# A change to a kernel

A Trainium2 kernel in raw Bass. Each change is traced through the code before it is run; then its result is given, and at the end why.

## The inputs

The reference program's inputs, by name, type and shape:

~~~text
x: float32 [3125, 128]
src: int32 [53125]
dst: int32 [53125]
L0_gnn_W: float32 [128, 128]
L0_gnn_b: float32 [128]
L0_gnn_gamma: float32 [128]
L0_gnn_beta: float32 [128]
L1_gnn_gcn_w: float32 [128, 128]
L1_gnn_gcn_b: float32 [128]
L1_gnn_gat_w: float32 [128, 256]
L1_gnn_att_src: float32 [2, 128]
L1_gnn_att_dst: float32 [2, 128]
L1_gnn_gat_b: float32 [128]
L1_gnn_ln_gamma: float32 [128]
L1_gnn_ln_beta: float32 [128]
L2_gnn_W: float32 [5, 256, 256]
L2_gnn_w_ih: float32 [768, 256]
L2_gnn_w_hh: float32 [768, 256]
L2_gnn_b_ih: float32 [768]
L2_gnn_b_hh: float32 [768]
L2_gnn_l0_w: float32 [256, 384]
L2_gnn_l0_b: float32 [256]
L2_gnn_l1_w: float32 [128, 256]
L2_gnn_l1_b: float32 [128]
L3_gnn_W_map: float32 [128, 128]
L3_gnn_b_map: float32 [128]
L3_gnn_W1: float32 [128, 64]
L3_gnn_att_src1: float32 [8, 8]
L3_gnn_att_dst1: float32 [8, 8]
L3_gnn_b1: float32 [64]
L3_gnn_W2: float32 [64, 128]
L3_gnn_att_src2: float32 [1, 128]
L3_gnn_att_dst2: float32 [1, 128]
L3_gnn_b2: float32 [128]
~~~

## The kernel

This version passes the check below. Parts that the changes do not touch are left out, as marked.

~~~python
from contextlib import ExitStack
import numpy as np
import concourse.bass as bass
from concourse import mybir
F32 = mybir.dt.float32
BF16 = mybir.dt.bfloat16
I32 = mybir.dt.int32
F16 = mybir.dt.float16
ALU = mybir.AluOpType
ACT = mybir.ActivationFunctionType
AX = mybir.AxisListType
P = 128
N = 3125
E = 53125
D = 128
NT = -(-N // P)
NP = NT * P
# ... lines 18 to 21 left out
ER = ET * P // EPR
ETR = EPR // P
REAL = ET + NT - 1
KJ = 8
KP = 59
STEPS = KP * KJ
HEADS = 8
ROWS = 64 + HEADS
# ... lines 30 to 32 left out
NEG = 0.2
EPS = 1e-5
S2 = 256
LAYERS = 5
W = 16
NW = 196
ND = NW * W
ROW = NT * W
# ... lines 41 to 45 left out
BP = BK * BJ
# ... lines 47 to 55 left out
GT = 3
NGC = 8
assert REAL % EG == 0 and REAL % 4 == 0 and ER * EPR == ET * P and REAL - KP < STEPS - KP < REAL
assert ND >= N and BP > BSTEPS and NMC * MC == ND and 2 * HALF == BP
class Chain:
    def __init__(self, nc, name):
        self.nc, self.name = nc, name
        self.done = nc.alloc_semaphore(name + "_done")
# ... lines 64 to 69 left out
    def together(self):
        return _Together(self)
# ... lines 72 to 75 left out
    def op(self, engine, build):
        self._queue(engine, build, 0)
# ... lines 78 to 102 left out
            def _(e):
                emit(e, queues["p"])
            @block.tensor
            def _(e):
                emit(e, queues["t"])
            @block.vector
            def _(e):
                emit(e, queues["v"])
            @block.scalar
            def _(e):
                emit(e, queues["a"])
            @block.sync
            def _(e):
                emit(e, queues["s"])
                for c in chains:
                    wait(e, c, c.counts, (0, 0, 0))
# ... lines 119 to 127 left out
def grid(ap, at, rows, width, pitch=EPR):
    return bass.AP(ap.tensor, ap.offset + at, [[pitch, rows], [1, width]])
def half_way(lo, hi):
    return lo + 4 * ((hi - lo + 4) // 8)
def over_nodes(ap, nt=NT):
    return ap.unsqueeze(1).to_broadcast([ap.shape[0], nt, ap.shape[1]])
def over_features(ap, w):
    return ap.unsqueeze(2).to_broadcast([ap.shape[0], ap.shape[1], w])
class EdgeTables:
    def __init__(self, k, st, ps):
        nc = k.nc
        self.k, self.ps = k, ps
        sb = lambda name, shape, dt=F32: k.sb("tables_" + name, shape, dt, st)
# ... lines 141 to 145 left out
        self.reached = sb("reached", [ER, ETR, STEPS], BF16)
# ... lines 147 to 158 left out
        (self.drawn, self.loaded, self.made, self.stored, self.counted, self.fetched, self.kept, self.turned, self.taken,
         self.placed, self.ended) = (
            nc.alloc_semaphore("tables_" + n) for n in (
                "drawn", "loaded", "made", "stored", "counted", "fetched", "kept", "turned", "taken", "placed", "ended"))
    def gpsimd(self, e):
        small = dict(allow_small_or_imprecise_dtypes=True)
# ... lines 165 to 191 left out
        k, ps, made = self.k, self.ps, self.made
# ... lines 193 to 256 left out
        k, ps = self.k, self.ps
# ... lines 258 to 267 left out
        at = slice(KP - 1, (KJ - 1) * KP, KP)
        e.scalar_tensor_tensor(k.last[:, at], k.valid[:, at], self.tail[:, 0:1], k.last[:, at], ALU.mult, ALU.max)
    def scalar_steps(self, e):
        k, ps = self.k, self.ps
# ... lines 272 to 276 left out
        ps = self.ps
# ... lines 278 to 285 left out
    def tensor_turn(self, e):
        ps, ident = self.ps, self.k.ident
# ... lines 288 to 296 left out
class Kernel:
# ... lines 298 to 300 left out
        self.count = 0
# ... lines 302 to 304 left out
    def sb(self, what, shape, dt=F32, stack=None, side=None):
        return (stack or self.stack).enter_context(self.nc.sbuf_tensor(self.name(what), shape, dt, side=side))
    def far(self, what, shape, dt=F32, stack=None):
        return self.sb(what, shape, dt, stack, "right")
    def dram(self, what, shape, dt=F32):
        return self.nc.dram_tensor(self.name(what), shape, dt, kind="Internal").ap()
    def psum(self, stack, shape=(P, 8, 512)):
        return stack.enter_context(self.nc.psum_tensor(self.name("psum"), list(shape), F32))
    def constants(self):
        sb = self.sb
        self.ident = sb("ident", [P, P])
        self.iota = sb("iota", [P, P])
        self.pidx = sb("pidx", [P, 1])
        self.ones = sb("ones", [P, P])
        self.live = sb("live", [P, P])
        self.dinv = sb("dinv", [P, NT])
        self.x = sb("x", [P, NT, D])
        self.row_scratch = self.dram("row_scratch", [STEPS * P], BF16)
        self.edge_scratch = self.dram("edge_scratch", [ET, 4 * P])
        c = self.c = Chain(self.nc, "c")
        self.lanes = ((Chain(self.nc, "low"), 0, SPLIT), (Chain(self.nc, "high"), SPLIT, NT))
        with c.together():
            c.op("p", lambda e: e.memset(self.ident[:], 0.0))
# ... lines 328 to 334 left out
        with c.together():
            c.op("p", lambda e: e.affine_select(out=self.ident[:], in_=self.ident[:], compare_op=ALU.not_equal,
                                                fill=1.0, base=0, pattern=[[-1, P]], channel_multiplier=1))
# ... lines 338 to 344 stand in the diff
        self.fold_1, self.fold_b = far("fold_1", [P, ROWS + HEADS]), far("fold_b", [P, ROWS + HEADS])
        self.out_r, self.tab_r = far("edge_out_r", [1, STEPS], I32), far("edge_tab_r", [1, STEPS], I32)
        self.floor, self.minus = far("edge_floor", [P, STEPS]), far("edge_minus", [P, STEPS])
        self.src_idx = far("src_idx", [P, STEPS], I32)
        self.valid = far("valid", [P, STEPS])
        self.last = far("last", [P, STEPS])
# ... lines 351 to 354 left out
    def adjacency(self, h, own, parts, norms):
        nc = self.nc
        self.adj = self.dram("adj", [P, NW + SPARE, ROW], F16)
        st = ExitStack()
# ... lines 359 to 362 left out
        tile_i, before = self.sb("node_tile", [P, NT], I32, st), self.sb("node_before", [P, NT], F32, st)
        scale, shift = self.sb("scale", [P, NT], F32, st), self.sb("shift", [P, NT], F32, st)
        dst_rows = self.dram("dst_rows", [NS, SE])
        iota_hot, iota_low = self.sb("iota_hot", [P, ROW], F16, st), self.sb("iota_low", [P, P], F16, st)
        ps = self.psum(st)
# ... lines 368 to 380 left out
    def adjacency_tables(self, ps, keyt, lowt, keep_r, dest_r, seam_r, iota_hot, iota_low, nodes, norm, fold, first_w):
        nc = self.nc
        st = ExitStack()
        sb = lambda *a: self.sb(*a, stack=st)
# ... lines 385 to 392 left out
        reached = sb("reached", [ER, 2, BP], BF16)
# ... lines 394 to 402 left out
        (loaded, stored, fetched, counted, made, turned, taken) = (nc.alloc_semaphore("pairs_" + n) for n in (
            "loaded", "stored", "fetched", "counted", "made", "turned", "taken"))
        drawn, nodes_in = nc.alloc_semaphore("pairs_drawn"), nc.alloc_semaphore("nodes_in")
        node, node_tile, before, dst_rows = nodes
        scale, shift = norm
# ... lines 408 to 413 left out
        numbered, spread, compared, tiled, normed, rooted, listed = (nc.alloc_semaphore("nodes_" + n) for n in (
            "numbered", "spread", "compared", "tiled", "normed", "rooted", "listed"))
        flat = ps[:].rearrange("p b n -> p (b n)")
        with nc.Block() as block:
            @block.gpsimd
            def _(e):
                small = dict(allow_small_or_imprecise_dtypes=True)
                e.iota(tile_no[:], [[1, 2]], base=0, channel_multiplier=2, **small)
                e.iota(step_row[:], [[1, BP]], base=0, channel_multiplier=0, **small)
                e.iota(step_c[:], [[BK, BJ]], base=0, channel_multiplier=1, **small)
                e.iota(hot_f[:], [[P, NT], [WORD, W]], base=0, channel_multiplier=0, **small)
                e.iota(spare_r[:], [[0, -(-BP // SPARE)], [1, SPARE]], base=NW, channel_multiplier=0, **small).then_inc(drawn, 1)
                e.iota(node_row[:], [[1, NP]], base=0, channel_multiplier=0, **small)
                e.iota(node[:], [[P, NT]], base=0, channel_multiplier=1, **small).then_inc(numbered, 1)
                e.wait_ge(made, 7)
                e.wait_ge(stored, 16)
                for j in range(BJ):
                    e.indirect_dma_start(out=rows[:, j, :], out_offset=None, in_=table,
                                         in_offset=bass.IndirectOffsetOnAxis(ap=tile_i[:, j:j + 1], axis=0)
                                         ).then_inc(fetched, 16)
# ... lines 434 to 538 left out
            def _(e):
                e.wait_ge(made, 15)
                e.copy(low_f[:], low_i[:]).then_inc(taken, 1)
                e.wait_ge(turned, 1)
                e.copy(lowt[:], ps[:, 4:6, 0:BP])
                e.wait_ge(normed, 4)
                e.sqrt(scale[:], scale[:]).then_inc(rooted, 1)
# ... lines 546 to 573 left out
    def adjacency_counts(self, ps, keyt, lowt, keep_r, dest_r, seam_r, iota_hot, iota_low, nodes, norm, fold, h, first_w, own,
                         parts, norms):
        nc = self.nc
        st = ExitStack()
# ... lines 578 to 588 left out
        node, node_tile, before, dst_rows = nodes
        scale, shift = norm
        near = self.sb("node_near", [P, NT, SE], F32, st)
        less = self.sb("node_less", [P, DG, SE], BF16, st)
        until, after = self.sb("node_until", [P, NT], F32, st), self.sb("node_after", [P, NT], F32, st)
        step_on = self.sb("node_step_on", [P, 2, P], F32, st)
        brought, under, summed, ended, moved, degree = (nc.alloc_semaphore("degree_" + n) for n in (
# ... lines 596 to 601 left out
        hw_made, hw_taken, rooted, norm_kept, norm_in = (nc.alloc_semaphore("first_" + n) for n in (
            "made", "taken", "rooted", "norm_kept", "norm_in"))
        hw_at = {240 + 11 * n: n for n in range(14)}
        group = lambda n: range(n // 2 * 4, min(NT, n // 2 * 4 + 4))
        folds, kept = nc.alloc_semaphore("fold_made"), nc.alloc_semaphore("fold_kept")
# ... lines 607 to 610 left out
            def _(e):
                for t in range(NT):
                    e.indirect_dma_start(out=near[:, t, :], out_offset=None, in_=dst_rows,
                                         in_offset=bass.IndirectOffsetOnAxis(ap=node_tile[:, t:t + 1], axis=0)
                                         ).then_inc(brought, 16)
# ... lines 616 to 793 left out
        st = ExitStack()
        ps = self.psum(st)
        cols = self.sb("gcn_adj", [P, 2, MC // W, ROW], F16, st)
        sums = self.sb("gcn_sums", [P, NP], F32, st)
        ident_h = self.sb("gcn_ident", [P, P], F16, st)
        moments, mean = self.sb("gcn_moments", [P, NGC, 6], F32, st), self.sb("gcn_mean", [P, 2], F32, st)
        vec = self.sb("gcn_vec", [P, 3], F32, st)
        scale, shift = self.sb("gcn_scale", [P, 1], F32, st), self.sb("gcn_shift", [P, 1], F32, st)
        gamma, beta, bias = (vec[:, i:i + 1] for i in range(3))
        near, far, agg, taken, own_in, seen, normed, rooted, eased, turned, added, given, also = (
            nc.alloc_semaphore("first_" + n) for n in (
                "near", "far", "agg", "taken_sums", "own_in", "seen", "normed", "root", "eased", "turned", "added", "given", "also"))
        loaded = [nc.alloc_semaphore(f"first_loaded{s}") for s in range(2)]
# ... lines 807 to 812 left out
            def _(e):
                for c, (lo, hi) in enumerate(spans):
                    if c >= 2:
                        e.wait_ge(agg, c - 1)
                    e.dma_start(cols[:, c % 2, 0:(hi - lo) // W, :], self.adj[:, lo // W:hi // W, :]).then_inc(loaded[c % 2], 16)
                    if c == 1:
                        for i, n in enumerate(("gamma", "beta", "b")):
                            e.dma_start(vec[:, i:i + 1], self.ins["L0_gnn_" + n].rearrange("(p a) -> p a", a=1)).then_inc(given, 16)
                        n = load(e, also)
                e.wait_ge(also, 16 * n)
            @block.scalar
            def _(e):
                for n in range(NT // grp):
                    at = slice(n * grp, (n + 1) * grp)
                    e.wait_ge(far, n + 1)
                    e.copy(parts[:, at, 1, :], own[:, at, :]).then_inc(near, 1)
                e.wait_ge(normed, 2)
                e.sqrt(scale[:], scale[:]).then_inc(rooted, 1)
                e.wait_ge(normed, 6)
                for q, (t0, t1) in enumerate(pieces):
                    at = slice(t0 * P, min(t1 * P, ND))
                    e.activation(sums[:, at], sums[:, at], ACT.Relu, scale=scale[:, 0:1], bias=shift[:, 0:1]).then_inc(eased, 1)
            @block.vector
            def _(e):
                def add_own(c):
                    e.wait_ge(loaded[c % 2], 16 * (c // 2) + 16)
                    for i, (t, p) in enumerate(tiles[c]):
                        at = cols[:, c % 2, 8 * i:8 * i + p // W, t * W:(t + 1) * W]
                        inst = e.tensor_tensor(at, at, ident_h[:, 0:p].rearrange("p (w n) -> p w n", n=W), ALU.add)
                    inst.then_inc(own_in, 1)
# ... lines 843 to 919 left out
        st = ExitStack()
        bias, gamma, beta = rows
        ps = self.psum(st)
        cols = self.sb("gcn_adj", [P, 2, MC // W, ROW], F16, st)
        sums = self.sb("gcn_sums", [P, 2, MC], F32, st)
        ident_h = self.sb("gcn_ident", [P, P], F16, st)
        stats, both = self.sb("gcn_stats", [P, NT, 6], F32, st), self.sb("gcn_both", [P, NT, 2], F32, st)
        scale, shift = self.sb("gcn_scale", [P, NT], F32, st), self.sb("gcn_shift", [P, NT], F32, st)
        near, far, agg, summed, turned, own_in, begun, steps, rooted, eased, back, kept = (
            nc.alloc_semaphore("second_" + n) for n in (
                "near", "far", "agg", "summed", "turned", "own_in", "begun", "steps", "rooted", "eased", "back", "kept"))
        loaded = [nc.alloc_semaphore(f"second_loaded{s}") for s in range(2)]
# ... lines 932 to 935 left out
            def _(e):
                for c, (lo, hi) in enumerate(spans):
                    if c >= 2:
                        e.wait_ge(agg, c - 1)
                    e.dma_start(cols[:, c % 2, 0:(hi - lo) // W, :], self.adj[:, lo // W:hi // W, :]).then_inc(loaded[c % 2], 16)
# ... lines 941 to 973 left out
                def add_own(c):
                    e.wait_ge(loaded[c % 2], 16 * (c // 2) + 16)
                    for i, (t, p) in enumerate(tiles[c]):
                        at = cols[:, c % 2, 8 * i:8 * i + p // W, t * W:(t + 1) * W]
                        inst = e.tensor_tensor(at, at, ident_h[:, 0:p].rearrange("p (w n) -> p w n", n=W), ALU.add)
                    inst.then_inc(own_in, 1)
# ... lines 980 to 1065 left out
    def run_lanes(self, *others):
        (low, _, _), (high, _, _) = self.lanes
        low.run(high, *others)
    def to_features(self, ps, h, ht, width=D):
        flat = ps[:].rearrange("p b n -> p (b n)")
        for c, lo, hi in self.lanes:
# ... lines 1072 to 1082 left out
    def layer_norm(self, st, x, d, gamma=None, beta=None, taken=None):
        stats = taken if taken is not None else self.sb("stats", [P, NT, 6], F32, st)
        both = self.sb("mean_var", [P, NT, 2], F32, st)
        scale, shift = self.sb("scale", [P, NT], F32, st), self.sb("shift", [P, NT], F32, st)
        for c, lo, hi in self.lanes:
# ... lines 1088 to 1115 left out
    def row(self, name, st, parts=P):
# ... lines 1117 to 1141 left out
        st = ExitStack()
# ... lines 1143 to 1147 left out
        ps = self.psum(st)
        inner = ExitStack()
        h, first = self.sb("h3", [P, NT, D], F32, inner), self.sb("first3", [P, NP], F32, inner)
        flat = ps[:].rearrange("p b n -> p (b n)")
        self.layer_norm(inner, self.x[:], h[:])
        self.to_features(ps, h, first)
        for lane, lo, hi in self.lanes:
            at = slice(lo, hi)
            def product(e, lo=lo, hi=hi):
                for t in range(lo, hi):
                    last = e.matmul(flat[:, t * P:t * P + ROWS + HEADS], first[:, t * P:(t + 1) * P], self.fold_1[:],
                                    start=True, stop=True)
                return last
# ... lines 1161 to 1172 left out
        heads = hx[:, :, 0:64].rearrange("p t (h c) -> p t h c", h=HEADS)
        for lane, lo, hi in self.lanes:
# ... lines 1175 to 1181 left out
    def edge_chunks(self, ps, table, acc, ad, high, tab):
        nc = self.nc
        st = ExitStack()
        floor, minus, out_r, tab_r = self.floor, self.minus, self.out_r, self.tab_r
        begun = nc.alloc_semaphore("edge_begun")
# ... lines 1187 to 1208 left out
        flat = ps[:].rearrange("p b n -> p (b n)")
# ... lines 1210 to 1215 left out
        size = [min(KP, REAL - c * KP) for c in range(KJ)]
        steps = lambda c: slice(c * KP, c * KP + size[c])
        per_step = lambda t: t.unsqueeze(2).to_broadcast([P, t.shape[1], HEADS])
        per_node = lambda t: t.unsqueeze(2).to_broadcast([P, NT, HEADS])
        channels = lambda t: t.unsqueeze(3).to_broadcast([P, t.shape[1], HEADS, 8])
        by_head = lambda t: t.rearrange("p s (h c) -> p s h c", h=HEADS)
        with nc.Block() as block:
            @block.gpsimd
            def _(e):
                for c in range(KJ):
                    if c >= 2:
                        e.wait_ge(summed, c - 1)
                    for s in range(size[c]):
                        k = c * KP + s
                        e.indirect_dma_start(out=rows[:, c % 2, s, 0:ROWS], out_offset=None, in_=table,
                                             in_offset=bass.IndirectOffsetOnAxis(ap=self.src_idx[:, k:k + 1], axis=0)
                                             ).then_inc(fetched[c % 2], 16)
            @block.sync
            def _(e):
                for g in range(groups):
                    if g >= 2:
                        e.wait_ge(hots_t, g - 1)
                    of = self.row_scratch[g * EG * P:(g + 1) * EG * P]
                    e.dma_start(place[:, g % 2, :], of.partition_broadcast(P)).then_inc(placed[g % 2], 16)
# ... lines 1240 to 1388 left out
            def _(e):
# ... lines 1390 to 1394 left out
                for c in range(KJ):
# ... lines 1396 to 1441 left out
                    mm.then_inc(summed, 1)
                for r in out_regs + tab_regs:
                    e.free_register(r)
        nc.clear_and_free_semaphores([
            hots_t, products, added, masks, logits, lines, first, ends_up, ends_in, carries, carries_up, carries_in, second,
            peaks, peaks_up, tops, falls, weights, filled, marks, scaled, offs, hots, zeroed, summed, taken, present, larger,
            rising, eased, joined, begun] + placed + fetched)
        st.close()
# ... lines 1450 to 1456 stand in the diff
        node_a = self.sb("gat_node_a", [P, NT, 2, heads], F32, st)
        q, as2, as8 = (self.sb("gat_" + n, [P, NT, heads], F32, st) for n in ("q", "as2", "as8"))
        wide_d = self.sb("gat_wide_d", [kdim, heads, P], F32, st)
# ... lines 1460 to 1528 stand in the diff
        tiles = [[(t, min(P, hi - t * P)) for t in range(lo // P, -(-hi // P))] for lo, hi in span]
        wide, nt = 4 * P, 4
        total = heads * NT
# ... lines 1532 to 1537 left out
        ad_rows = self.sb("gat_ad_rows", [P, heads, ND], F32, st)
# ... lines 1539 to 1543 left out
        peak = self.sb("gat_peak", [P, heads, nt], F32, st)
        r2 = self.sb("gat_r2", [P, heads, nt], F32, st)
        r2_parts = self.sb("gat_r2_parts", [P, nt, heads, 3], BF16, st)
# ... lines 1547 to 1555 stand in the diff
        dst = node_a[:, :, 1, :].rearrange("p t h -> p h t")
        width = lambda u: span[u][1] - span[u][0]
        items = 9 + heads
# ... lines 1559 to 1567 left out
        turn_at = {first_after(u) + 2 * h: (u, h) for u in range(1, nu) for h in range(heads)}
        def out_at(s, i):
            return 2 * (s % 2) + i // 3, (i % 3) * (D + 1)
        def runs(u):
            full = sum(p == P for t, p in tiles[u])
            return [(0, full, P)] + [(i, i + 1, p) for i, (t, p) in enumerate(tiles[u]) if p < P]
        with nc.Block() as block:
            @block.sync
            def _(e):
                for u, (lo, hi) in enumerate(span):
                    if u >= ring:
                        e.wait_ge(weighed, (u - ring + 1) * total)
                    e.dma_start(cols[:, u % ring, 0:(hi - lo) // W, :], self.adj[:, lo // W:hi // W, :]).then_inc(loaded[u % ring], 16)
                if load:
                    load(e, also)
            @block.vector
            def _(e):
                def add_own(u):
                    e.wait_ge(loaded[u % ring], 16 * (u // ring) + 16)
                    for i, (t, p) in enumerate(tiles[u]):
                        at = cols[:, u % ring, 8 * i:8 * i + p // W, t * W:(t + 1) * W]
                        inst = e.tensor_tensor(at, at, ident_h[:, 0:p].rearrange("p (w n) -> p w n", n=W), ALU.add)
                    inst.then_inc(own, 1)
                def highest(u, j):
                    hi, h = divmod(j, heads)
                    two = j % 2
                    at = acc[:, u % 2, two, 0:width(u)]
# ... lines 1595 to 1602 stand in the diff
                        e.tensor_scalar(on, of, q[:, hi, h:h + 1], None, ALU.min).then_inc(most, 1)
                    else:
                        e.wait_ge(most, u * ends + j - 1)
                        e.scalar_tensor_tensor(on, of, q[:, hi, h:h + 1], on, ALU.min, ALU.max).then_inc(most, 1)
                    if heads == 1 and j == total - 1:
                        e.wait_ge(most, u * ends + total)
                        e.tensor_tensor(acc[:, u % 2, 0, 0:width(u)], acc[:, u % 2, 0, 0:width(u)],
                                        acc[:, u % 2, 1, 0:width(u)], ALU.max).then_inc(most, 1)
                def settle(u, n):
# ... lines 1612 to 1615 left out
                    if n < heads:
                        e.wait_ge(turned, u * heads + n + 1)
# ... lines 1618 to 1640 left out
                def weigh(g):
# ... lines 1642 to 1646 left out
                    e.scalar_tensor_tensor(on(pair, g % 2), on(above, g % 3), 1e30, cols[:, u % ring, 0:width(u) // W, hi * W:(hi + 1) * W],
                                           ALU.min, ALU.mult).then_inc(weighed, 1)
                def keep(s):
                    u, h = divmod(s, heads)
                    e.wait_ge(summed, (s + 1) * NT)
                    if s >= 2:
                        e.wait_ge(kept, s - 1)
# ... lines 1654 to 1656 left out
                    inst.then_inc(inverse, 1)
                    if h == 0:
                        return
                    e.wait_ge(inverse, s + 1)
                    e.wait_ge(kept, s)
                    for i, (t, p) in enumerate(tiles[u]):
                        b, a = out_at(s, i)
# ... lines 1664 to 1677 stand in the diff
                    settle(0, n)
                e.wait_ge(widened, heads * nu)
                e.memset(y[:, NT - 1, :], 0.0)
# ... lines 1681 to 1692 left out
            @block.scalar
            def _(e):
                def relu(g):
# ... lines 1696 to 1704 stand in the diff
                                 scale=1.0 - NEG).then_inc(relus, 1)
                def exp(g):
                    u, h, hi = g // total, g % total // NT, g % NT
                    e.wait_ge(lowered, g + 1)
                    if g >= 3:
                        e.wait_ge(weighed, g - 2)
                    e.activation(above[:, g % 3, 0:width(u)], ps[:, 4 + g % 3, 0:width(u)], ACT.Exp,
                                 bias=as2[:, hi, h:h + 1]).then_inc(exps, 1)
                def narrow(u):
                    w = width(u)
                    e.wait_ge(spread, u + 1)
                    if u >= 2:
                        e.wait_ge(lowered, (u - 1) * total)
                    inst = e.copy(r2_rows[:, u % 2, 0:w], ps[0:3 * heads, 7, 0:w])
                    inst.then_inc(rowed, 1)
                def keep(s):
                    u = s // heads
                    e.wait_ge(inverse, s + 1)
                    for i, (t, p) in enumerate(tiles[u]):
# ... lines 1724 to 1734 stand in the diff
                for g in range(every):
                    if g + 2 < every:
                        relu(g + 2)
# ... lines 1738 to 1745 left out
            def _(e):
                def turn(u, h):
                    e.wait_ge(most, (u + 1) * ends)
# ... lines 1749 to 1761 left out
                def lower(g):
                    u, h, hi = g // total, g % total // NT, g % NT
                    if hi == 0:
                        e.wait_ge(rowed, u + 1)
                    e.wait_ge(relus, g + 1)
                    e.matmul(ps[:, 4 + g % 3, 0:width(u)], pick[:, h, :], r2_rows[:, u % 2, 0:width(u)], start=False, stop=False,
                             skip_group_check=True).then_inc(lowered, 1)
                def total_of(g):
                    s, hi = divmod(g, NT)
                    u, h = divmod(s, heads)
                    e.wait_ge(weighed, g + 1)
                    if hi == 0 and s >= 2:
                        e.wait_ge(kept, s - 1)
                    for i, (t, p) in enumerate(tiles[u]):
                        b, a = out_at(s, i)
# ... lines 1777 to 1792 stand in the diff
                lower(0)
                lower(1)
                for g in range(every):
# ... lines 1796 to 1816 stand in the diff
        w1, stats = self.sb("w1_gcn", [P, D], F32, inner), self.sb("stats1", [P, NT, 6], F32, inner)
        att, prod = self.sb("att", [P, 2, 2 * D], F32, inner), self.sb("prod", [P, 2, 2, D], F32, inner)
        h = self.sb("h0", [P, NT, D], F32, inner)
# ... lines 1820 to 1823 left out
        def load(e, done):
# ... lines 1825 to 1834 left out
        by_feature = self.sb("ht", [P, NP], F32, turn)
        ps = self.psum(turn)
        flat = ps[:].rearrange("p b n -> p (b n)")
# ... lines 1838 to 1840 left out
        for lane, lo, hi in self.lanes:
            at = slice(lo, hi)
            def product(e, lo=lo, hi=hi):
                for t in range(lo, hi):
                    last = e.matmul(by_node[:, t, :], by_feature[:, t * P:(t + 1) * P], w1[:], start=True, stop=True)
                return last
# ... lines 1847 to 1850 left out
        def weights(e, done):
# ... lines 1852 to 1854 left out
            e.wait_ge(done, 2)
            e.tensor_reduce(wa[:], prod[:], AX.X, ALU.add)
# ... lines 1857 to 1863 stand in the diff
        self.whh = self.far("whh", [P, 2, 3 * S2], F32, self.gated_stack)
        self.bih, self.bhh = (self.far(n, [P, 6], F32, self.gated_stack) for n in ("bih", "bhh"))
        def finish(y):
            last = ExitStack()
# ... lines 1868 to 1877 left out
        def load(e, done):
# ... lines 1879 to 1886 left out
    def gated_layer(self):
        nc, c = self.nc, self.c
        st = ExitStack()
# ... lines 1890 to 1912 left out
        ps = self.psum(loop)
        flat = ps[:].rearrange("p b n -> p (b n)")
# ... lines 1915 to 1925 left out
        for lane, lo, hi in self.lanes:
            at, live = slice(lo, hi), slice(lo * P, min(hi * P, ND))
            def turn(e, lo=lo, hi=hi):
                for t in range(lo, hi):
                    last = e.transpose(flat[:, t * P:(t + 1) * P], h[:, t, :], self.ident[:])
# ... lines 1931 to 1950 left out
        ps = self.psum(mlp)
        y1 = self.sb("y1", [P, 2, ND], F32, mlp)
        y2 = self.sb("y2", [P, ND], F32, mlp)
        made, taken, turned, x_in, rest, given, gave, folds, got = (nc.alloc_semaphore("mlp_" + n) for n in (
# ... lines 1955 to 1962 left out
        def weights(e):
# ... lines 1964 to 1981 left out
        flat = ps[:].rearrange("p b n -> p (b n)")
        added = nc.alloc_semaphore("mlp_added")
# ... lines 1984 to 1986 left out
            def _(e):
                edges.gpsimd(e)
            @block.sync
            def _(e):
                edges.sync_loads(e)
                for t, v in ((wm[:], ins["L3_gnn_W_map"]), (w1[:, 0, :], ins["L3_gnn_W1"]), (self.w2[:], ins["L3_gnn_W2"]),
                             (bm[:], ins["L3_gnn_b_map"].rearrange("(p a) -> p a", a=1))):
                    e.dma_start(t, v).then_inc(rest, 16)
                for t, n in ((att1, 1), (att2, 2)):
                    for j, way in enumerate(("src", "dst")):
                        e.dma_start(t[:, j, :], line(ins[f"L3_gnn_att_{way}{n}"]).partition_broadcast(t.shape[0])).then_inc(rest, 16)
                for t, v in ((self.row_1, ins["L3_gnn_b1"]), (self.row_2, ins["L3_gnn_b2"])):
                    e.dma_start(t[:], line(v).partition_broadcast(P)).then_inc(rest, 16)
                e.dma_start(flat_x, away[0, :, :]).then_inc(x_in, 16)
                edges.sync_stores(e)
# ... lines 2002 to 2031 left out
            def _(e):
                for n, (w, m, sources, out, bias) in enumerate(stages):
                    for q in range(NMC):
                        e.wait_ge(made, n * NMC + q + 1)
                        e.activation(out[:, q * MC:(q + 1) * MC], ps[:, q, 0:MC], ACT.Relu, bias=bias).then_inc(taken, 1)
                edges.scalar_steps(e)
            @block.vector
            def _(e):
                edges.vector_rows(e, weights)
                e.wait_ge(x_in, 16)
                for t0, t1, p in ((0, 8, P), (8, 16, P), (16, NT - 1, P), (NT - 1, NT, ND - (NT - 1) * P)):
                    e.wait_ge(turned, t1)
                    inst = e.tensor_tensor(flat_x[0:p, t0 * P:t1 * P], flat_x[0:p, t0 * P:t1 * P], flat[0:p, t0 * P:t1 * P],
                                           ALU.add)
                inst.then_inc(added, 1)
                edges.vector_steps(e)
        mlp.close()
        st.close()
    def gated_steps(self, ps, state, parts, brz, cols, folded, work, load_dense):
        nc = self.nc
        st = ExitStack()
        most = max(min(GT * P * (c + 1), ND) - GT * P * c if c < NGC - 1 else ND - GT * P * c for c in range(NGC))
# ... lines 2054 to 2060 left out
        agg, summed, made, reset, update, tanhs, steps, turned, part, spare, weights = (
            nc.alloc_semaphore("gates_" + w) for w in (
                "agg", "summed", "made", "reset", "update", "tanh", "steps", "turned", "part", "left", "weights"))
        loaded = [nc.alloc_semaphore(f"gates_loaded{b}") for b in range(2)]
        last = LAYERS * NGC
# ... lines 2066 to 2077 left out
        with nc.Block() as block:
            @block.sync
            def _(e):
                for i in range(2, last):
                    lo, hi = span(i)
                    e.wait_ge(agg, i - 1)
                    e.dma_start(cols[:, i % 2, 0:(hi - lo) // W, :], self.adj[:, lo // W:hi // W, :]).then_inc(loaded[i % 2], 16)
                    if i % NGC == 0:
                        e.wait_ge(made, 8 * i)
                        e.dma_start(folded[:].rearrange("p m w -> p (m w)"), self.folded_rows[i // NGC]).then_inc(weights, 16)
                    if i == last - NGC + 2:
                        load_dense(e)
            @block.tensor
            def _(e):
# ... lines 2092 to 2102 left out
                def gates(i):
# ... lines 2104 to 2108 left out
                    for f in range(2):
                        r, hn, z = (slice(g * S2 + f * P, g * S2 + (f + 1) * P) for g in (0, 2, 1))
                        count = 2 * i + f
# ... lines 2112 to 2265 left out
    def gat_gat_layer(self):
        c = self.c
        st = ExitStack()
        b1, b2 = self.row_1, self.row_2
        g = self.sb("g3", [P, NT, 64], F32, st)
        ht = self.sb("ht3", [P, NP], F32, st)
        def elu(heads):
            last = ExitStack()
# ... lines 2274 to 2290 left out
        def finish(v):
            for lane, lo, hi in self.lanes:
                at = slice(lo, hi)
                lane.op("v", lambda e, at=at: e.tensor_tensor(v[:, at, :], v[:, at, :], over_nodes(b2[:], at.stop - at.start), ALU.add))
                lane.op("v", lambda e, at=at: e.tensor_tensor(self.x[:, at, :], self.x[:, at, :], v[:, at, :], ALU.add))
                rows = slice(lo * P, min(hi, NT - 1) * P)
                lane.dma("s", node_rows(self.out[rows, :]), self.x[:, lo:min(hi, NT - 1), :])
# ... lines 2298 to 2304 stand in the diff
    with k.stack:
        k.constants()
# ... lines 2307 to 2325 left out
~~~

## The check

Each version is built for the chip and then run in the instruction-level simulator with its race detector on. The run must end, and the outputs must be finite and agree with the reference within bounds. A version can fail by a data race, a semaphore race, a deadlock, NaN or inf, wrong values, a read of memory that it has not written, or a refusal by the build. The simulator fills memory that was never written with NaN and refuses most reads of bytes that still belong to an earlier tile. The race detector takes semaphore waits and drains, with what follows from them, as order. Queue order serves between TensorE's matmuls and transposes, except in the row-tile case below; on another engine it does not order a compute instruction's write after an earlier compute instruction's read, whatever the distance. It also counts as data races, when nothing orders them, two engines on one PSUM bank and 32-partition quadrant, reads included; two matmuls from different row tiles of one tiling mode into one bank and quadrant; and two Pool instructions in which different Q7 cores both read or both write the same 16 partitions, the cores being counted from each operand's start partition. A wait on an engine's compute instruction covers its earlier compute instructions. Most reads of SBUF or PSUM bytes last written under another tensor's name are refused, padding included.

## Change 1, to the kernel above

~~~diff
--- before.py
+++ after.py
@@ -338,7 +338,8 @@
             c.op("v", lambda e: e.memset(self.live[0:LAST, :], 1.0))
     def edge_places(self):
         self.row_2 = self.far("b2", [P, D])
-        self.w2, self.wa2 = self.far("w2", [64, D]), self.far("wa2", [64, 2, 1])
+        self.w_all2 = self.far("w2", [64, D + 2])
+        self.w2, self.wa2 = self.w_all2[:, 0:D], self.w_all2[:, D:D + 2].rearrange("p (a h) -> p a h", a=2)
         self.edge_stack = ExitStack()
         far = lambda *a: self.far(*a, stack=self.edge_stack)
         self.row_1 = far("b1", [P, 64])
@@ -1450,7 +1451,7 @@
     def dense_attend(self, ht, weights, heads, finish, load=None):
         c = self.c
         st = ExitStack()
-        w, wa, _ = weights
+        w, wa = weights
         kdim = w.shape[0]
         h1 = self.sb("gat_h", [P, NT, heads, D + 1], F32, st)
         y = ht[:].rearrange("p (t w) -> p t w", w=D)
@@ -1460,69 +1461,13 @@
         b4, shift = self.sb("gat_b4", [P, heads], F32, st), self.sb("gat_shift", [P, heads], F32, st)
         ident_h = self.sb("ident_h", [P, P], F16, st)
         ps = self.psum(st)
-        inner = ExitStack()
-        size = self.sb("gat_size", [P, heads, NT], F32, inner)
-        most = self.sb("gat_most", [P, heads], F32, inner)
-        spread = self.sb("gat_spread", [P, heads, P], F32, inner)
-        flat = ps[:].rearrange("p b n -> p (b n)")
-        with c.together():
-            c.op("p", lambda e: e.memset(h1[:, :, :, D:D + 1], 1.0))
-            c.op("v", lambda e: e.tensor_copy(ident_h[:], self.ident[:]))
-        for lane, lo, hi in self.lanes:
-            at = slice(lo, hi)
-            for n in range(heads):
-                def product(e, n=n, lo=lo, hi=hi):
-                    for t in range(lo, hi):
-                        last = e.matmul(flat[:, t * P:(t + 1) * P], ht[0:kdim, t * P:(t + 1) * P],
-                                        w[:, n * P:(n + 1) * P], start=True, stop=True)
-                    return last
-                lane.op("t", product)
-                half = half_way(lo, hi)
-                with lane.together():
-                    for engine, t0, t1 in (("v", lo, half), ("a", half, hi)):
-                        lane.op(engine, lambda e, engine=engine, t0=t0, t1=t1, n=n:
-                                (e.copy if engine == "a" else e.tensor_copy)(
-                                    h1[:, t0:t1, n, 0:D], flat[:, t0 * P:t1 * P].rearrange("p (t w) -> p t w", w=P)))
-            bank = 7 if hi == NT else 0
-            def attention(e, lo=lo, hi=hi, bank=bank):
-                for t in range(lo, hi):
-                    last = e.matmul(ps[:, bank, t * 2 * heads:(t + 1) * 2 * heads], ht[0:kdim, t * P:(t + 1) * P],
-                                    wa[:].rearrange("p a h -> p (a h)"), start=True, stop=True)
-                return last
-            lane.op("t", attention)
-            lane.op("v", lambda e, at=at, bank=bank: e.tensor_copy(
-                node_a[:, at, :, :].rearrange("p t a h -> p (t a h)"), ps[:, bank, at.start * 2 * heads:at.stop * 2 * heads]))
-        self.run_lanes(c)
-        source = node_a[:, :, 0, :]
-        per_node = lambda t: t[:].unsqueeze(1).to_broadcast([P, NT, heads])
-        with c.together():
-            c.op("v", lambda e: e.scalar_tensor_tensor(size[:], source.rearrange("p t h -> p h t"), -1.0,
-                                                       source.rearrange("p t h -> p h t"), ALU.mult, ALU.max))
-            c.op("v", lambda e: e.tensor_scalar(as2[:], source, NEG, None, ALU.mult))
-            c.op("v", lambda e: e.tensor_scalar(as8[:], source, 1.0 - NEG, None, ALU.mult))
-            c.op("v", lambda e: e.tensor_copy(wide_d[:], over_features(wa[:, 1, :], P)))
-        c.op("v", lambda e: e.tensor_reduce(most[:], size[:], AX.X, ALU.max))
-        with c.together():
-            for n in range(heads):
-                c.op("v", lambda e, n=n: e.tensor_scalar(spread[:, n, :], self.ident[:], most[:, n:n + 1], None, ALU.mult))
-        c.op("t", lambda e: e.matmul(ps[:, 0, 0:heads * P], self.ones[:], spread[:].rearrange("p h n -> p (h n)"),
-                                     start=True, stop=True))
-        c.op("v", lambda e: e.tensor_reduce(most[:], ps[:, 0, 0:heads * P].rearrange("p (h n) -> p h n", h=heads), AX.X, ALU.max))
-        c.op("v", lambda e: e.tensor_scalar(b4[:], most[:], 1e-30, 4.0, ALU.max, ALU.mult))
-        with c.together():
-            c.op("v", lambda e: e.tensor_scalar(shift[:], b4[:], -0.5 - 2.0 ** -20, None, ALU.mult))
-            c.op("v", lambda e: e.reciprocal(most[:], b4[:]))
-        c.op("v", lambda e: e.tensor_tensor(q[:], source, per_node(most), ALU.mult))
-        c.op("v", lambda e: e.tensor_scalar(q[:], q[:], 0.5, None, ALU.add))
-        c.run()
-        inner.close()
-        self.dense_weights(ps, h1, y, node_a, q, as2, as8, b4, shift, ident_h, wide_d, ht, heads, load)
+        self.dense_weights(ps, h1, y, node_a, q, as2, as8, b4, shift, ident_h, wide_d, ht, w, wa, heads, load)
         finish(y)
         st.close()
-    def dense_weights(self, ps, h1, y, node_a, q, as2, as8, b4, shift, ident_h, wide_d, ht, heads, load):
+    def dense_weights(self, ps, h1, y, node_a, q, as2, as8, b4, shift, ident_h, wide_d, ht, w_all, wa, heads, load):
         nc = self.nc
         st = ExitStack()
-        count = [3, 3, 3, 4, 4, 4, 4]
+        count = [2, 3, 4, 4, 4, 4, 4]
         first = [sum(count[:u]) for u in range(len(count))]
         nu = len(count)
         span = [(P * first[u], min(ND, P * (first[u] + count[u]))) for u in range(nu)]
@@ -1547,9 +1492,19 @@
         above = self.sb("gat_above", [P, 3, wide], F32, st)
         pair = self.sb("gat_pair", [P, 2, wide], F32, st)
         recip = self.sb("gat_recip", [P, 2, nt], F32, st)
+        bound = self.sb("gat_most", [P, heads], F32, st)
+        size = above[:, 0, 0:total].rearrange("p (h t) -> p h t", h=heads)
+        spread_m = pair[:, 0, 0:heads * P].rearrange("p (h n) -> p h n", h=heads)
+        source = node_a[:, :, 0, :]
+        kdim, each = wide_d.shape[0], heads * (D + 2)
+        per_bank = 512 // each
+        group = [(lo, min(NT, lo + per_bank)) for lo in range(0, NT, per_bank)]
+        ng = len(group)
+        by_group = lambda n: ps[:, n % 4, 0:each * (group[n][1] - group[n][0])].rearrange("p (t w) -> p t w", w=each)
+        staged = ng + heads * nu
         names = ("most", "turned", "small", "spread", "rowed", "wide", "copied", "primed", "relus", "lowered", "exps", "weighed",
-                 "summed", "inverse", "kept", "own", "set")
-        most, turned, small, spread, rowed, widened, copied, primed, relus, lowered, exps, weighed, summed, inverse, kept, own, ready = (
+                 "summed", "inverse", "kept", "own", "set", "given", "terms", "step", "reach", "reached")
+        most, turned, small, spread, rowed, widened, copied, primed, relus, lowered, exps, weighed, summed, inverse, kept, own, ready, given, terms, step, reach, reached = (
             nc.alloc_semaphore(self.name("gat_" + n)) for n in names)
         loaded = [nc.alloc_semaphore(self.name(f"gat_loaded{b}")) for b in range(ring)]
         also = nc.alloc_semaphore(self.name("gat_also")) if load else None
@@ -1595,8 +1550,10 @@
                     of = cols[:, u % ring, 0:width(u) // W, hi * W:(hi + 1) * W]
                     on = at.rearrange("p (w n) -> p w n", n=W)
                     if j == 0:
-                        add_own(u)
+                        if u:
+                            add_own(u)
                         e.wait_ge(own, u + 1)
+                        e.wait_ge(step, 8)
                     if j < 2:
                         if u >= 2:
                             e.wait_ge(turned, (u - 1) * heads)
@@ -1664,14 +1621,47 @@
                         inst = e.scalar_tensor_tensor(y[0:p, t, :], ps[0:p, b, a:a + D], recip[0:p, s % 2, i:i + 1], y[0:p, t, :],
                                                       ALU.mult, ALU.add)
                     inst.then_inc(kept, 1)
+                def terms_bound():
+                    for n, (lo, up) in enumerate(group):
+                        e.wait_ge(given, n + 1)
+                        e.tensor_copy(node_a[:, lo:up, :, :].rearrange("p t a h -> p t (a h)"),
+                                      by_group(n)[:, :, heads * D:each]).then_inc(terms, 1)
+                    e.wait_ge(terms, ng)
+                    by_head = source.rearrange("p t h -> p h t")
+                    e.scalar_tensor_tensor(size, by_head, -1.0, by_head, ALU.mult, ALU.max).then_inc(step, 1)
+                    e.wait_ge(step, 1)
+                    e.tensor_reduce(bound[:], size, AX.X, ALU.max).then_inc(step, 1)
+                    e.wait_ge(step, 2)
+                    for n in range(heads):
+                        inst = e.tensor_scalar(spread_m[:, n, :], self.ident[:], bound[:, n:n + 1], None, ALU.mult)
+                    inst.then_inc(reach, 1)
+                    e.tensor_scalar(as2[:], source, NEG, None, ALU.mult)
+                    e.tensor_scalar(as8[:], source, 1.0 - NEG, None, ALU.mult).then_inc(step, 1)
+                    add_own(0)
+                    e.wait_ge(reached, 1)
+                    e.tensor_reduce(bound[:], ps[:, 7, 0:heads * P].rearrange("p (h n) -> p h n", h=heads), AX.X,
+                                    ALU.max).then_inc(step, 1)
+                    e.wait_ge(step, 4)
+                    e.tensor_scalar(b4[:], bound[:], 1e-30, 4.0, ALU.max, ALU.mult).then_inc(step, 1)
+                    e.wait_ge(step, 5)
+                    e.tensor_scalar(shift[:], b4[:], -0.5 - 2.0 ** -20, None, ALU.mult)
+                    e.reciprocal(bound[:], b4[:]).then_inc(step, 1)
+                    e.wait_ge(step, 6)
+                    e.tensor_tensor(q[:], source, over_nodes(bound[:]), ALU.mult).then_inc(step, 1)
+                    e.wait_ge(step, 7)
+                    e.tensor_scalar(q[:], q[:], 0.5, None, ALU.add).then_inc(step, 1)
                 e.memset(high[:], 0.5)
                 e.memset(none_3[:], 0.0)
+                e.memset(h1[:, :, :, D:D + 1], 1.0)
+                e.tensor_copy(ident_h[:], self.ident[:])
+                e.tensor_copy(wide_d[:], over_features(wa[:, 1, :], P))
                 for h in range(heads):
                     inst = e.tensor_reduce(pick_f[:, h, :], self.ident[0:3 * heads, 3 * h:3 * h + 3].unsqueeze(1).to_broadcast(
                         [3 * heads, P, 3]), AX.X, ALU.add)
                 inst.then_inc(ready, 1)
                 e.wait_ge(ready, 1)
                 e.tensor_copy(pick[:], pick_f[:]).then_inc(ready, 1)
+                terms_bound()
                 for j in range(total):
                     highest(0, j)
                 for n in range(items):
@@ -1696,9 +1686,10 @@
                     u, h, hi = g // total, g % total // NT, g % NT
                     lo, up = span[u]
                     if hi == 0:
-                        e.wait_ge(copied, heads * nu)
+                        e.wait_ge(copied, staged)
                     if g == 0:
                         e.wait_ge(primed, 1)
+                        e.wait_ge(step, 8)
                     if g >= 3:
                         e.wait_ge(exps, g - 2)
                     e.activation(ps[:, 4 + g % 3, 0:up - lo], ad_rows[:, h, lo:up], ACT.Relu, bias=as8[:, hi, h:h + 1],
@@ -1724,11 +1715,16 @@
                         b, a = out_at(s, i)
                         inst = e.mul(y[0:p, t, :], ps[0:p, b, a:a + D], recip[0:p, s % 2, i:i + 1])
                     inst.then_inc(kept, 1)
+                e.activation(above[:, 2, 0:1], self.ones[:, 0:1], ACT.Exp)
+                for n, (lo, up) in enumerate(group):
+                    e.wait_ge(terms, n + 1)
+                    e.copy(h1[:, lo:up, :, 0:D], by_group(n)[:, :, 0:heads * D].rearrange(
+                        "p t (h w) -> p t h w", h=heads)).then_inc(copied, 1)
                 for n in range(heads * nu):
                     h, u = divmod(n, nu)
                     lo, up = span[u]
                     e.wait_ge(widened, n + 1)
-                    e.copy(ad_rows[:, h, lo:up], ps[:, n % 4, 0:up - lo]).then_inc(copied, 1)
+                    e.copy(ad_rows[:, h, lo:up], ps[:, (ng + n) % 4, 0:up - lo]).then_inc(copied, 1)
                 relu(0)
                 relu(1)
                 narrow(0)
@@ -1777,16 +1773,24 @@
                         mm = e.matmul(ps[0:p, b, a:a + D + 1], pair[:, g % 2, i * P:i * P + p], h1[:, hi, h, :],
                                       start=hi == 0 and i % 3 == 0, stop=hi == NT - 1, skip_group_check=True)
                     mm.then_inc(summed, 1)
+                for n, (lo, up) in enumerate(group):
+                    if n >= 4:
+                        e.wait_ge(copied, n - 3)
+                    for t in range(lo, up):
+                        mm = e.matmul(by_group(n)[:, t - lo, :], ht[0:kdim, t * P:(t + 1) * P], w_all[:], start=True, stop=True)
+                    mm.then_inc(given, 1)
                 e.wait_ge(ready, 2)
                 for b in range(3):
                     mm = e.matmul(ps[:, 4 + b, :], pick[:, 0, :], none_3[:], start=True, stop=False, skip_group_check=True)
                 mm.then_inc(primed, 1)
+                e.wait_ge(reach, 1)
+                e.matmul(ps[:, 7, 0:heads * P], self.ones[:], spread_m.rearrange("p h n -> p (h n)"),
+                         start=True, stop=True).then_inc(reached, 1)
                 for n in range(heads * nu):
                     h, u = divmod(n, nu)
                     lo, up = span[u]
-                    if n >= 4:
-                        e.wait_ge(copied, n - 3)
-                    e.matmul(ps[:, n % 4, 0:up - lo], wide_d[:, h, :], ht[0:wide_d.shape[0], lo:up], start=True, stop=True).then_inc(widened, 1)
+                    e.wait_ge(copied, ng + n - 3)
+                    e.matmul(ps[:, (ng + n) % 4, 0:up - lo], wide_d[:, h, :], ht[0:wide_d.shape[0], lo:up], start=True, stop=True).then_inc(widened, 1)
                 for h in range(heads):
                     turn(0, h)
                 rows(0)
@@ -1796,21 +1800,22 @@
                     if g + 2 < every:
                         lower(g + 2)
                     if g == 0:
-                        e.wait_ge(copied, heads * nu)
+                        e.wait_ge(copied, staged)
                     total_of(g)
                     if g in turn_at:
                         turn(*turn_at[g])
                     if g in rows_at:
                         rows(rows_at[g])
         if heads == 2:
-            nc.clear_and_free_semaphores([most, turned, small, spread, rowed, widened, copied, primed, relus, lowered, exps, weighed, summed, inverse, kept, own, ready] + loaded + [also])
+            nc.clear_and_free_semaphores([most, turned, small, spread, rowed, widened, copied, primed, relus, lowered, exps, weighed, summed, inverse, kept, own, ready, given, terms, step, reach, reached] + loaded + [also])
         st.close()
     def gcn_layers(self):
         c, ins = self.c, self.ins
         st = ExitStack()
         self.rows_1 = [self.sb(n, [P, D], F32, st) for n in ("gcn_bias", "ln_gamma", "ln_beta", "gat_bias")]
         ht = self.sb("ht1", [P, NP], F32, st)
-        w, wa = self.sb("gat_w", [P, 2 * D], F32, st), self.sb("gat_wa", [P, 2, 2], F32, st)
+        w_all = self.sb("gat_w", [P, 2 * D + 4], F32, st)
+        w, wa = w_all[:, 0:2 * D], w_all[:, 2 * D:2 * D + 4].rearrange("p (a h) -> p a h", a=2)
         inner = ExitStack()
         parts = self.sb("gcn_parts", [P, NT, 3, D], BF16, inner)
         own = self.sb("own", [P, NT, D], F32, inner)
@@ -1857,7 +1862,7 @@
         self.gcn_second(own, parts, h, ht, self.rows_1[0:3], weights)
         inner.close()
         self.gcn_stack = st
-        return ht, (w, wa, None)
+        return ht, (w_all, wa)
     def two_head_layer(self, ht, weights):
         _, g, b, bias = self.rows_1
         self.gated_stack = ExitStack()
@@ -2298,7 +2303,7 @@
                 if hi == NT:
                     lane.dma("s", self.out[(NT - 1) * P:N, :], self.x[0:LAST, NT - 1, :])
             self.run_lanes()
-        self.dense_attend(ht, (self.w2, self.wa2, None), 1, finish)
+        self.dense_attend(ht, (self.w_all2, self.wa2), 1, finish)
         st.close()
 def build(nc, ins, out):
     k = Kernel(nc, ins, out)
~~~

### Trace

1. Hunks in order.
 - `edge_places`: `w_all2` [64, 130] replaces `w2` and `wa2`, which become column views of it.
 - `dense_attend`: the chain block goes (products, attention terms, bound, `q`); `inner` goes.
 - `dense_weights`: takes `w_all, wa`; `count` becomes [2, 3, 4, 4, 4, 4, 4].
 - Tables: new `bound`; `size` is a view of `above[:, 0]`, `spread_m` of `pair[:, 0]`; `group`, `staged`; semaphores `given`, `terms`, `step`, `reach`, `reached`.
 - Vector: `add_own(0)` moves, `terms_bound` is added, memsets and copies move in.
 - Scalar: a one-column Exp, group copies to `h1`, `ad_rows` banks shifted by `ng`.
 - Tensor: group matmuls in banks 0-3, bound matmul in bank 7, widening shifted by `ng`.
 - Semaphore clearing list; `gcn_layers` with `w_all` [P, 260]; both call sites.

2. Shapes. NT = 25, ND = 3136. With two heads `each` = 260, `per_bank` = 1, `ng` = 25. With one head `each` = 130, `per_bank` = 3, `ng` = 9, the last group holding one tile. A bank takes 260 or 390 fp32, under 512. `w_all` has 260 or 130 columns, equal to `each`. The terms sit at `heads * D:each`, where `wa` is viewed as (a h), matching the `t (a h)` view of `node_a`. `wide_d.shape[0]` is `kdim`, 128 or 64, matching `w_all`'s partitions. Shapes agree.

3. `count`. The sum is 2+3+20 = 25. The starts are 0, 2, 5, 9, 13, 17, 21; the last span is 2688 to 3136, width 448, as before. The largest unit has 4 tiles, within `nt = 4` and `wide = 512`. Unit 0 has 2 tiles, both full, in one output bank; `start=hi == 0 and i % 3 == 0` opens it. Work per unit is `total`, independent of the count. Some schedule lines (1559 to 1567) are left out and are not guessed at.

4. Is a bank of 0-3 reused before both readers finish? Group n is in bank n % 4. Vector waits `given` n+1, copies the terms, raises `terms`. Scalar waits `terms` n+1, copies into `h1`, raises `copied`. Tensor at n=4 waits `copied` 1: group 0 was read by Scalar, and before that by Vector. At n=24 it waits `copied` 21, so group 20 is free. Vector and Scalar never share a bank: Vector reaches group n+4 only after `given` n+5, which needs `copied` n+1. The Trainium skill's PSUM page warns that reads against reads collide as well; this handshake excludes that.

5. Three matmuls with `start=True` in one bank with one head: the second clears the written-bits of the first's columns. The Trainium skill's PSUM page says only bits are cleared, not data, and none of these columns accumulates. The values survive.

6. Widening after the groups. Index m = ng + n uses bank m % 4 and waits `copied` m-3, that is, item m-4 copied. For ng=25, n=0: bank 1, wait 22, group 21 (bank 1) copied. For ng=9, n=0: bank 1, wait 6, group 5 copied. For n=13 with two heads: m=38, wait 35. Scalar reads the same `(ng + n) % 4`. `staged` is 25+14 = 39 or 9+7 = 16, the exact final `copied` count. `total_of` and `relu` wait for it before the banks and rows are used.

7. The `step` counter. Increments: size 1, first reduce 2, `as8` 3, second reduce 4, `b4` 5, reciprocal 6, `q` 7, `q` shifted 8. Waits: 1, 2, 4, 5, 6, 7, then 8 in `highest` and in `relu`. Each names the preceding producer. Does the second reduce overwrite `bound` while the `spread_m` instructions still read it? Their last one raises `reach`; Tensor waits `reach` 1; Vector waits `reached` 1 before the reduce. Ordered. The reciprocal overwrites `bound` after `step` 5, which covers the read by `b4`. `shift` is covered by the wait on 6.

8. Borrowed buffers. `size` in `above[:, 0]`: Vector writes and reads it; Scalar's `exp(0)` writes there after `relu(0)` waited `step` 8. `spread_m` in `pair[:, 0]`: Tensor reads it, and Vector holds `reached` before any `weigh`. Both are read under the name that wrote them. `above[:, 2, 0:1]` gets the Exp of 1.0, which is finite; `exp(2)` writes it later, after a `lowered` wait that follows Tensor's wait on `relus`, which comes after that Exp in Scalar's queue. Closed by `e.wait_ge(lowered, g + 1)`.

9. Moved setup. `ident_h` is written before the `ready` increment and Vector waits `ready` 1, so `add_own` is ordered after it. `wide_d` reaches Tensor through `e.wait_ge(ready, 2)`. The ones column of `h1` reaches `total_of` through `weighed`, later in Vector; Scalar writes only columns 0:D, so the bytes are disjoint. `as2` and `as8` reach Scalar through `step` 8.

10. Bank 7. Tensor writes it after `reach`; Vector reads it after `reached`. `turn(0, h)` waits `most`, which follows `step` 8, so the read is over before bank 7 can be reused. Banks 4-6 are primed before that, and only Scalar's relu follows, after `primed`.

11. Does anything wait in a circle? Tensor's groups need Scalar, which needs Vector's terms; before `terms_bound` Vector waits only for its own `ready`. `add_own(0)` needs the first DMA, which sync issues without a wait. Vector then waits `reached`; Tensor needs only `ready` 2 and `reach` for it. The widening needs Scalar alone. `highest(0, j)` runs before the wait for `widened`, and needs only `step` and `own`. `add_own(0)` runs once, since `if u:` skips it in `highest`. No cycle.

12. `y` is a view of `ht`, which the group matmuls now read inside this block. The memset of `y` still waits `widened` = heads * nu; the group matmuls stand earlier on Tensor, so the wait covers them. `ht` columns 3136 to 3200 were read by the removed product loop too (`t < NT`), so no new bytes are read.

13. The removed `self.run_lanes(c)` might have flushed operations that earlier code queued. The printed callers do not show it: `gcn_second` ends with its own block on the visible lines, and `elu` (2274 to 2290) is left out. This remains the main unseen dependency.

14. Legality and space. Matmul moving widths of 260 and 130 fp32 are under 512; Vector and Scalar read PSUM; Pool no longer takes part. Each Vector instruction has at most one PSUM tensor input. SBUF growth is `bound`, 8 bytes or less per partition before padding, with the column merges neutral, so no sum is needed. Five more semaphores are in the clearing list for two heads.

15. No fault follows from the printed lines. The riskiest new access is the rewriting of `bound` by the second reduce, closed by `e.wait_ge(reached, 1)`; next is the reuse of banks 0-3 by three engines, closed by the `terms` and `copied` waits. The forecast is a pass, with the left-out queue contents as the remaining doubt.

Verdict before the run: it passes the check (chance of passing: 82 in 100).

### Result

The version failed with a semaphore race.

~~~text
SemaphoreRace: Activation (I-15803) increments semaphore 161:gat_copied_154 from 0 to 1 but is not ordered after Pool (I-13612), which cleared it: on hardware the increment may land before that and be discarded.
~~~

## Trying a fix

The message says that Activation's increment of semaphore 161, `gat_copied_154`, from 0 to 1 has no order after Pool's I-13612, which cleared that number. The increment is the first group copy in `dense_weights`. It waits `terms` from Vector, which waits `given` from Tensor; neither those waits nor the load on sync leads back to Pool. Likely the clear closes the preceding phase, `gcn_second`, and the number was then allocated again. Before the change, Pool's memset of `h1`, `self.run_lanes(c)` and `c.run()` stood between. Removing them and moving the memset to Vector set the fault off. A repair must order every engine after Pool's clear, because other semaphores may be recycled too. One Pool operation run through the old chains before the block supplies this without another recycled semaphore.

~~~diff
--- before.py
+++ after.py
@@ -1462,4 +1462,6 @@
         ident_h = self.sb("ident_h", [P, P], F16, st)
         ps = self.psum(st)
+        c.op("p", lambda e: e.memset(h1[:, :, :, D:D + 1], 1.0))
+        self.run_lanes(c)
         self.dense_weights(ps, h1, y, node_a, q, as2, as8, b4, shift, ident_h, wide_d, ht, w, wa, heads, load)
         finish(y)
@@ -1653,5 +1655,4 @@
                 e.memset(high[:], 0.5)
                 e.memset(none_3[:], 0.0)
-                e.memset(h1[:, :, :, D:D + 1], 1.0)
                 e.tensor_copy(ident_h[:], self.ident[:])
                 e.tensor_copy(wide_d[:], over_features(wa[:, 1, :], P))
~~~

Pool's memset follows its clear, sync waits for the chain's count, and the end of that block should bring all engines together before `dense_weights` begins, as the old setup blocks did. The products, terms and bound stay in the new block. The new risks are the left-out body of `run` with two empty lanes, and a later fault that this early race hid, for instance in the schedule or in the reused buffers. No tensor or semaphore is added, so a pass is likely. Chance of passing: 77 in 100.

The patched version passed the check.

The run confirms that the order after Pool's clear was missing and that this patch supplies it; the patched version was not run on a chip. Which phase cleared the number remains a guess, as does the meeting of engines at the block's end, which rests on left-out lines. If the engines do meet there, they also wait for the memset of `h1`, which the fault does not need. Neither hunk was tested alone.

## Why change 1 failed

The rule comes from the message: an increment of a semaphore that has been cleared needs an order after the clear, because the chip may otherwise discard it. Fresh allocation in the code does not supply that order.

Before the change, the setup run stood between any earlier clear and this block. Its Pool memset in chain `c` came before the chain's later Vector and Tensor operations.

A chip could be harmed: the Trainium skill's architecture page says that engines synchronise only through semaphores, and a discarded `copied` increment would leave a wait unmet.

The trace in hindsight. Step 14 was the miss: "Pool no longer takes part" was recorded as a point of legality, and nothing was asked about what Pool's part had ordered. Step 13 looked at the removed `self.run_lanes(c)` only for queued operations. Step 9 followed the ones column of `h1` only as data, up to `total_of`, and step 11 noted that sync issues its first DMA "without a wait" only as proof against deadlock.

The printed code showed the danger. `nc.clear_and_free_semaphores` ends `edge_chunks`, and another list ends the two-head call, while `dense_weights` allocates its semaphores afresh and has no Pool body. Asking, for the first increment on each engine, what orders it after an earlier clear would have found no answer. The patched version answers it with a run of the chains before the block.

Step 10 is also loose: "only Scalar's relu follows" in banks 4-6 leaves out `lower`, which writes them, and `exp`, which reads them. Step 11 says that `highest(0, j)` needs only `step` and `own`; it also waits for `most`, which Vector itself raises, so no circle follows. Step 13 says that `gcn_second` ends with its own block "on the visible lines", but lines 980 to 1065 are left out and its end is not shown. Step 15 says that "No fault follows from the printed lines" and ranks `bound` and banks 0-3 as the riskiest points. Its forecast of a pass was false, and the order after an earlier clear is not among its risks. The sums in steps 2, 6 and 7 hold.

To carry over. When a change removes or moves an instruction, a wait or a block that stood between a clear of semaphores and code that may use the same numbers again, name the wait or barrier that orders each engine's first increment of them after the clear.
